# A change to a kernel

A Trainium2 kernel in raw Bass. Each change is traced through the code before it is run; then its result is given, and at the end why.

## The inputs

From the reference program:

~~~python
kernel_name = 'mk_audio_tower_d1_tok_audfeat768_r4_c40f69'
~~~

The reference program's inputs, by name, type and shape:

~~~text
x: float32 [64, 256, 192]
L0_tok_Wq: float32 [8, 16]
L0_tok_bq: float32 [8]
L0_tok_Wkv: float32 [16, 16]
L0_tok_bkv: float32 [8]
L0_attn_Wq: float32 [192, 768]
L0_attn_Wk: float32 [192, 192]
L0_attn_Wv: float32 [192, 192]
L0_attn_Wo: float32 [768, 192]
L0_ffn_in_weight: float32 [768, 192]
L0_ffn_in_bias: float32 [768]
L0_ffn_out_weight: float32 [768, 192]
~~~

## The kernel

This version passes the check below. Parts that the changes do not touch are left out, as marked.

~~~python
from contextlib import ExitStack
import numpy as np
import concourse.bass as bass
from concourse import mybir
ALU = mybir.AluOpType
ACT = mybir.ActivationFunctionType
F32 = mybir.dt.float32
F32R = mybir.dt.float32r
BF16 = mybir.dt.bfloat16
AX_X = mybir.AxisListType.X
P = 128
D = 192
D2 = D - P
DP = 2 * P
T = 16
T2 = T // 2
NH, NKV, HD = 12, 3, 64
REP = NH // NKV
DQ, DKV = NH * HD, NKV * HD
BANKW = 384
HALF = HD // 2
HID = 768
NM = HID // P
SCALE = float(np.float32((HD * 4 / 12) ** -0.5))
TOK_SCALE = float(np.float32(1.0) / np.sqrt(np.float32(D)))
EPS = 1e-5
NEG = -1e30
def const_tables():
    inv = (1.0 / np.power(np.float32(10000.0), np.arange(0, HD, 2, dtype=np.float32) / np.float32(HD))).astype(np.float32)
    fr = np.outer(np.arange(P, dtype=np.float32), inv).astype(np.float32)
    cos, sin = np.cos(fr).astype(np.float32), np.sin(fr).astype(np.float32)
    row = np.arange(P)
    blk = (row[:, None] // T2 == row[None, :] // T2)
    return {
        "ident": np.eye(P, dtype=np.float32),
        "rope_c": np.concatenate([cos, cos], 1),
        "rope_s": np.concatenate([sin, -sin], 1),
        "score_mask": np.where(blk, 0.0, NEG).astype(np.float32),
        "block_ones": (row[:, None] // T == np.arange(P // 2)[None, :] // T2).astype(np.float32),
        "head_sel": np.repeat(np.eye(NH, dtype=np.float32), P, axis=1),
    }
def program(nc, x, w_tok, b_tok, bq_row, w_att1, w_att2, wo, w_in1, w_in2, b_in, w_out,
            c_ident, c_rope_c, c_rope_s, c_mask, c_blk, c_sel, out):
    NSEQ = x.shape[0]
    NP = NSEQ // 2
    with ExitStack() as ctx:
        def sb(name, shape, dt=F32):
            return ctx.enter_context(nc.sbuf_tensor(name, shape, dt))
        def sem(name):
            return ctx.enter_context(nc.semaphore(name))
        RING = [ctx.enter_context(nc.psum_tensor(f"ring{a}", [P, 1536], F32)) for a in range(2)]
        B6 = ctx.enter_context(nc.psum_tensor("bank6", [P, 512], F32))
        B7 = ctx.enter_context(nc.psum_tensor("bank7", [P, 512], F32))
        ident, rope_c, rope_s = sb("ident", [P, P]), sb("rope_c", [P, HD]), sb("rope_s", [P, HD])
        smask, blk = sb("smask", [P, P]), sb("blk", [P, P // 2])
        sel_f, sel = sb("sel_f", [NH, NH * P]), sb("sel", [P, NH * P], BF16)
        half_neg = sb("half_neg", [P, 2])
        wrep = sb("wrep", [P, 3, T2])
        bd_qk, bd_v = sb("bd_qk", [P, P]), sb("bd_v", [P, P // 2])
        bqk_row, bias_rows = sb("bqk_row", [P, DP]), sb("bias_rows", [P, 2])
        bias_sc = sb("bias_sc", [P, 1])
        w_raw1, w_raw2 = sb("w_raw1", [P, 1152]), sb("w_raw2", [P, 1152])
        WH1, WL1, W2S = (sb(n, [P, 1152], F32R) for n in ("WH1", "WL1", "W2S"))
        wo_sb = sb("wo_sb", [P, NM, D])
        win_raw = sb("win_raw", [P, 2 * HID])
        FH1, FL1, F2S = (sb(n, [P, HID], F32R) for n in ("FH1", "FL1", "F2S"))
        b_hid, wout_sb = sb("b_hid", [P, NM]), sb("wout_sb", [P, NM, D])
        x_sb = sb("x_sb", [P, 2, 2, D])
        qkT1, qkT2 = sb("qkT1", [P, 2, DP]), sb("qkT2", [D2, 2, DP])
        t_s, t_e, t_a, t_aT = (sb(n, [P, 2, P]) for n in ("t_s", "t_e", "t_a", "t_aT"))
        t_max, t_neg, t_sum, t_rs = (sb(n, [P, 2]) for n in ("t_max", "t_neg", "t_sum", "t_rs"))
        t_v, h_next, h_cur = (sb(n, [P, 2, D]) for n in ("t_v", "h_next", "h_cur"))
        st1, mv1, ve1, rs1 = sb("st1", [P, 2, 6]), sb("mv1", [P, 2, 2]), sb("ve1", [P, 2]), sb("rs1", [P, 2])
        xn = sb("xn", [P, 2, DP])
        XH, XL = sb("XH", [P, 2, DP], F32R), sb("XL", [P, 2, DP], F32R)
        rot_c, rot_s = sb("rot_c", [P, 2, DQ + DKV]), sb("rot_s", [P, 2, DQ + DKV])
        q_tok, k_tok = sb("q_tok", [P, 2, DQ]), sb("k_tok", [P, 2, NKV, 2, HD])
        QH, QL = sb("QH", [P, 2, DQ], F32R), sb("QL", [P, 2, DQ], F32R)
        KH, KL = sb("KH", [P, 2, NKV, 2 * P], F32R), sb("KL", [P, 2, NKV, 2 * P], F32R)
        m_q, negmT = sb("m_q", [P, 2, NH]), sb("negmT", [P, 2, P], BF16)
        E = sb("E", [P, 2, NKV, 512])
        v1 = sb("v1", [P, 2, NKV, HD + 1])
        rden, O_sb, OT = sb("rden", [P, 2, 2, 6]), sb("O_sb", [P, 2, DQ]), sb("OT", [P, 2, DQ])
        h2 = sb("h2", [P, 2, D])
        st2, mv2, ve2, rs2 = sb("st2", [P, 2, 6]), sb("mv2", [P, 2, 2]), sb("ve2", [P, 2]), sb("rs2", [P, 2])
        hn = sb("hn", [P, 2, DP])
        HH, HL = sb("HH", [P, 2, 2, P], F32R), sb("HL", [P, 2, 2, P], F32R)
        G, out_sb = sb("G", [P, NM, 2 * P]), sb("out_sb", [P, 2, D])
        s_const, s_w1, s_w2, s_w3 = sem("s_const"), sem("s_w1"), sem("s_w2"), sem("s_w3")
        s_scaled, s_bd, s_split, s_zero, s_sel = (
            sem(n) for n in ("s_scaled", "s_bd", "s_split", "s_zero", "s_sel"))
        pool_passed, dve_passed = sem("pool_passed"), sem("dve_passed")
# ... lines 93 to 95 left out
        t_exp, t_rcp, t_norm = sem("t_exp"), sem("t_rcp"), sem("t_norm")
        aT_out, v_out, h_out = sem("aT_out"), sem("v_out"), sem("h_out")
        ln1_st, ln1_mv, ln1_ve, ln1_rs, xn_out = (
            sem(n) for n in ("ln1_st", "ln1_mv", "ln1_ve", "ln1_rs", "xn_out"))
        h_kept = sem("h_kept")
        xT_mm, XH_out, XL_out = sem("xT_mm"), sem("XH_out"), sem("XL_out")
        qkv_mm = sem("qkv_mm")
        rot_out = sem("rot_out")
        v1_out, q_out = sem("v1_out"), sem("q_out")
        qT_mm, QH_out, KH_out, QL_out = (sem(n) for n in ("qT_mm", "QH_out", "KH_out", "QL_out"))
        mx_mm, m_out, mT_mm, negm_out = (sem(n) for n in ("mx_mm", "m_out", "mT_mm", "negm_out"))
        st_mm, exp_out = sem("st_mm"), sem("exp_out")
        pv_mm, rden_out, O_out, oT_mm, OT_out = (sem(n) for n in ("pv_mm", "rden_out", "O_out", "oT_mm", "OT_out"))
        y_mm, h2_out = sem("y_mm"), sem("h2_out")
        ln2_st, ln2_mv, ln2_ve, ln2_rs, hn_out = (
            sem(n) for n in ("ln2_st", "ln2_mv", "ln2_ve", "ln2_rs", "hn_out"))
        hT_mm, HH_out, HL_out = sem("hT_mm"), sem("HH_out"), sem("HL_out")
        hid_mm = sem("hid_mm")
        gelu_out = sem("gelu_out")
        ffn_mm, res_out, stored = sem("ffn_mm"), sem("res_out"), sem("stored")
        x_dram = x.rearrange("s (i r) d -> s r i d", i=2)
        block = ctx.enter_context(nc.Block())
        def need(eng, s, value):
            if not isinstance(value, int) or value > 0:
                eng.wait_ge(s, value)
        def wait_apart(eng, passed, *waits):
            for s, v in waits:
                need(eng, s, v)
            eng.sem_inc(passed, 1)
        def run(eng, step):
# ... lines 126 to 128 left out
            with eng.Fori(2, NP - 1) as p:
                step(p, True, True, True)
            step(NP - 1, True, False, True)
            step(NP, False, False, True)
        @block.sync
        def _(sp):
            for dst, src in ((ident, c_ident), (blk, c_blk), (smask, c_mask), (rope_c, c_rope_c),
                             (rope_s, c_rope_s), (sel_f, c_sel)):
                sp.dma_start(dst[:], src).then_inc(s_const, 16)
            for dst, src in ((wrep[:].rearrange("p j s -> p (j s)"), w_tok), (bias_rows[:], b_tok),
                             (bqk_row[:, 0:P], bq_row)):
                sp.dma_start(dst, src).then_inc(s_w1, 16)
            def step(p, att, tok, ffn):
                if tok:
                    n = p + 1
                    need(sp, h_mm, n)
                    for a in range(2):
                        sp.dma_start(x_sb[:, :, a, :], x_dram[bass.ds(2 * n + a, 1)].rearrange("o r i d -> (o r) i d")
                                     ).then_inc(x_loaded, 16)
                if ffn:
                    n = p - 1
                    sp.wait_ge(res_out, n + 1)
                    sp.dma_start(out[bass.ds(2 * n, 2)].rearrange("a r d -> r a d"), out_sb[:]).then_inc(stored, 16)
            step(-1, False, True, False)
            step(0, True, True, False)
            step(1, True, True, True)
            with sp.Fori(2, NP - 1) as p:
                step(p, True, True, True)
            step(NP - 1, True, False, True)
            step(NP, False, False, True)
            sp.wait_ge(stored, 16 * NP)
        @block.scalar
        def _(act):
            for dst, src in ((w_raw1, w_att1), (w_raw2, w_att2)):
                act.dma_start(dst[:], src).then_inc(s_w2, 16)
            for dst, src in ((win_raw[:, 0:HID], w_in1), (win_raw[:, HID:2 * HID], w_in2), (b_hid[:], b_in),
                             (wo_sb[:], wo.rearrange("(m r) d -> r m d", r=P)),
                             (wout_sb[:], w_out.rearrange("(m r) d -> r m d", r=P))):
# ... lines 167 to 181 stand in the diff
                        act.wait_ge(hid_mm, 3 * (p - 1) + m // 2 + 1)
                        bank = (B7, B6, B7)[m // 2]
                        nc.scalar.activation(G[:, m, :], bank[:, (m % 2) * DP:(m % 2 + 1) * DP], ACT.Gelu,
                                             bias=b_hid[:, m:m + 1]).then_inc(gelu_out, 1)
# ... lines 186 to 215 stand in the diff
                    act.wait_ge(h_mm, n + 1)
# ... lines 217 to 226 stand in the diff
            nc.gpsimd.memset(half_neg[:], -0.5).then_inc(s_zero, 1)
            nc.gpsimd.memset(v1[:, :, :, HD:HD + 1], 1.0).then_inc(s_zero, 1)
            for zeroed in (KH[:], KL[:]):
# ... lines 230 to 245 stand in the diff
                            pool.wait_ge(rot_out, 6 * p + 3 * a + b + 1)
                            if b < 2:
                                c = slice(b * BANKW, (b + 1) * BANKW)
                                nc.gpsimd.tensor_tensor(q_tok[:, a, c], rot_c[:, a, c], rot_s[:, a, c],
                                                        ALU.add).then_inc(q_out, 1)
                            else:
                                c = slice(DQ, DQ + DKV)
# ... lines 253 to 282 stand in the diff
            dve.wait_ge(s_const, 16 * 6)
            dve.wait_ge(s_w1, 16 * 3)
            nc.vector.tensor_scalar(wrep[:, 0, :], wrep[:, 0, :], TOK_SCALE, None, ALU.mult).then_inc(s_scaled, 1)
            nc.vector.tensor_scalar(bias_sc[:], bias_rows[:, 0:1], TOK_SCALE, None, ALU.mult).then_inc(s_scaled, 1)
            nc.vector.tensor_scalar(bqk_row[:, 0:P], bqk_row[:, 0:P], TOK_SCALE, None, ALU.mult).then_inc(s_scaled, 1)
            nc.vector.memset(bqk_row[:, P:DP], 0.0).then_inc(s_scaled, 1)
            dve.wait_ge(s_scaled, 4)
            blk_v = blk[:].rearrange("p (b s) -> p b s", s=T2)
            for j, dst in ((0, bd_qk[:, 0:P // 2]), (1, bd_qk[:, P // 2:P]), (2, bd_v[:])):
                nc.vector.tensor_tensor(dst.rearrange("p (b s) -> p b s", s=T2), blk_v,
                                        wrep[:, j:j + 1, :].broadcast_to([P, 8, T2]), ALU.mult).then_inc(s_bd, 1)
            dve.wait_ge(s_zero, 6)
            nc.vector.tensor_copy(sel[0:NH], sel_f[:]).then_inc(s_sel, 1)
            dve.wait_ge(s_w2, 16 * 2)
            nc.vector.tensor_copy(WH1[:], w_raw1[:]).then_inc(s_split, 1)
            nc.vector.tensor_copy(W2S[:], w_raw2[:]).then_inc(s_split, 1)
            dve.wait_ge(s_split, 2)
            nc.vector.tensor_tensor(WL1[:], w_raw1[:], WH1[:].bitcast(F32), ALU.subtract).then_inc(s_split, 1)
            nc.vector.tensor_tensor(W2S[D2:P, :], w_raw2[D2:P, :], W2S[D2:P, :].bitcast(F32),
                                    ALU.subtract).then_inc(s_split, 1)
            dve.wait_ge(s_w3, 16 * 5)
            nc.vector.tensor_copy(FH1[:], win_raw[:, 0:HID]).then_inc(s_split, 1)
            nc.vector.tensor_copy(F2S[:], win_raw[:, HID:2 * HID]).then_inc(s_split, 1)
            dve.wait_ge(s_split, 6)
            nc.vector.tensor_tensor(FL1[:], win_raw[:, 0:HID], FH1[:].bitcast(F32), ALU.subtract).then_inc(s_split, 1)
            nc.vector.tensor_tensor(F2S[D2:P, :], win_raw[D2:P, HID:2 * HID], F2S[D2:P, :].bitcast(F32),
                                    ALU.subtract).then_inc(s_split, 1)
            def stats(src, st, mv, a, s_st, s_mv, done):
# ... lines 311 to 365 stand in the diff
                        dve.wait_ge(s_bd, 3)
                    nc.vector.tensor_tensor(qkT1[:], B6[:].rearrange("p (a c) -> p a c", a=2),
                                            bqk_row[:].rearrange("p (o c) -> p o c", o=1).broadcast_to([P, 2, DP]), ALU.add)
                    nc.vector.tensor_tensor(qkT2[:], B7[0:D2, :].rearrange("p (a c) -> p a c", a=2),
# ... lines 370 to 383 stand in the diff
                                            smask[:].rearrange("p (o c) -> p o c", o=1).broadcast_to([P, 2, P]),
# ... lines 385 to 407 stand in the diff
                        nc.vector.tensor_tensor(h2[:, a, :], RING[a][:, 1024:1024 + D], h_cur[:, a, :],
# ... lines 409 to 414 stand in the diff
            def group(out_ap, terms):
                for i, (lhsT, rhs) in enumerate(terms):
                    last = nc.tensor.matmul(out_ap, lhsT, rhs, start=(i == 0), stop=(i == len(terms) - 1))
                return last
            pe.wait_ge(s_const, 16 * 6)
            pe.wait_ge(s_w3, 16 * 5)
            pe.wait_ge(s_split, 8)
            pe.wait_ge(s_bd, 3)
# ... lines 423 to 485 stand in the diff
                            nc.tensor.matmul(dst, x_sb[:, i, a, 0:P], bd_qk[:], start=True, stop=True)
# ... lines 487 to 502 stand in the diff
                        last = nc.tensor.matmul(B6[i * D2:(i + 1) * D2, 0:2 * D], bd_v[:],
                                                x_sb[:, i].rearrange("p a d -> p (a d)"), start=True, stop=True)
                    last.then_inc(v_mm, 1)
                    for a in range(2):
                        last = group(B7[:, a * P:(a + 1) * P], (
# ... lines 508 to 546 stand in the diff
                    for i in range(2):
                        nc.tensor.matmul(B6[i * D2:(i + 1) * D2, 0:2 * D], bd_qk[:, 0:P // 2],
                                         x_sb[:, i].rearrange("p a d -> p (a d)"), start=True, stop=False,
                                         skip_group_check=True)
                    for a in range(2):
                        last = nc.tensor.matmul(B6[:, a * D:(a + 1) * D], t_aT[:, a, :], t_v[:, a, :],
# ... lines 553 to 563 stand in the diff
                              [(OT[:, a, t * P:(t + 1) * P], wo_sb[:, t, :]) for t in range(6)]).then_inc(y_mm, 1)
            run(pe, step)
def laid_out(x, tok_Wq, tok_bq, tok_Wkv, tok_bkv, Wq, Wk, Wv, Wo, in_weight, in_bias, out_weight):
    w_att = np.concatenate([Wq, Wk, Wv], axis=1)
    w_in = in_weight.T
    return {
        "x": x,
        "w_tok": np.tile(np.concatenate([tok_Wq.T, tok_Wkv.T], axis=1), (P // T, 1)),
        "b_tok": np.tile(np.stack([tok_bq, tok_bkv], axis=1), (P // T2, 1)),
        "bq_row": np.tile(tok_bq[None, :], (P, P // T2)),
        "w_att1": w_att[0:P], "w_att2": np.concatenate([w_att[P:D], w_att[P:D]], axis=0),
        "wo": Wo,
        "w_in1": w_in[0:P], "w_in2": np.concatenate([w_in[P:D], w_in[P:D]], axis=0),
        "b_in": in_bias.reshape(NM, P).T,
        "w_out": out_weight,
    }
_INS = ["x", "L0_tok_Wq", "L0_tok_bq", "L0_tok_Wkv", "L0_tok_bkv", "L0_attn_Wq", "L0_attn_Wk", "L0_attn_Wv",
        "L0_attn_Wo", "L0_ffn_in_weight", "L0_ffn_in_bias", "L0_ffn_out_weight"]
def kernel(**inputs):
    import numpy as _np
    import concourse.bacc as _bacc
    from concourse import mybir as _mybir
    from concourse.bass_utils import run_bass_kernel_spmd as _run
# ... lines 587 to 597 left out
~~~

## The check

Each version is built for the chip and then run in the instruction-level simulator with its race detector on. The run must end, and the outputs must be finite and agree with the reference within bounds. A version can fail by a data race, a semaphore race, a deadlock, NaN or inf, wrong values, a read of memory that it has not written, or a refusal by the build. The simulator fills memory that was never written with NaN and refuses most reads of bytes that still belong to an earlier tile. The race detector takes semaphore waits and drains, with what follows from them, as order. Queue order serves between TensorE's matmuls and transposes, except in the row-tile case below; on another engine it does not order a compute instruction's write after an earlier compute instruction's read, whatever the distance. It also counts as data races, when nothing orders them, two engines on one PSUM bank and 32-partition quadrant, reads included; two matmuls from different row tiles of one tiling mode into one bank and quadrant; and two Pool instructions in which different Q7 cores both read or both write the same 16 partitions, the cores being counted from each operand's start partition. A wait on an engine's compute instruction covers its earlier compute instructions. Most reads of SBUF or PSUM bytes last written under another tensor's name are refused, padding included.

## Change 1, to the kernel above

~~~diff
--- before.py
+++ after.py
@@ -167,15 +167,9 @@
                 act.dma_start(dst, src).then_inc(s_w3, 16)
             def step(p, att, tok, ffn):
                 n = p + 1
-                if att:
-                    for a in range(2):
-                        act.wait_ge(xT_mm, 2 * p + a + 1)
-                        need(act, qkv_mm, 6 * (p - 1) + 3 * a + 3)
-                        nc.scalar.copy(XH[:, a, :], RING[a][:, 0:DP]).then_inc(XH_out, 1)
                 if ffn:
                     act.wait_ge(hT_mm, p)
                     nc.scalar.copy(HH[:].rearrange("p c a t -> p (c a t)"), B6[:]).then_inc(HH_out, 1)
-                if ffn:
                     if isinstance(p, int) and p == 1:
                         act.wait_ge(s_w3, 16 * 5)
                     for m in range(NM):
@@ -186,30 +180,33 @@
                 if att:
                     for a in range(2):
                         act.wait_ge(qT_mm, 2 * p + a + 1)
-                        need(act, st_mm, 6 * (p - 1) + 3 * a + 3)
+                        nc.scalar.copy(QH[:, a, :], RING[a][:, 0:DQ]).then_inc(QH_out, 1)
                         if isinstance(p, int) and p == 0 and a == 0:
                             act.wait_ge(s_zero, 6)
                         for k in range(2):
                             rows = slice(k * HD, (k + 1) * HD)
                             nc.scalar.copy(KH[rows, a, :, k * P:(k + 1) * P], RING[a][rows, 1024:1024 + 2 * DKV].rearrange(
                                 "p (g t) -> p g t", g=NKV)).then_inc(KH_out, 1)
-                        nc.scalar.copy(QH[:, a, :], RING[a][:, 0:DQ]).then_inc(QH_out, 1)
                 if tok:
                     act.wait_ge(v_mm, n + 1)
                     if isinstance(p, int) and p == -1:
                         act.wait_ge(s_w1, 16 * 3)
                     nc.scalar.activation(t_v[:], B6[:, 0:2 * D].rearrange("p (a d) -> p a d", a=2), ACT.Identity,
                                          bias=bias_rows[:, 1:2]).then_inc(v_out, 1)
+                def score_exp(a, g):
+                    act.wait_ge(st_mm, 6 * p + 3 * a + g + 1)
+                    nc.scalar.activation(E[:, a, g, :], RING[a][:, 512 * g:512 * (g + 1)], ACT.Exp,
+                                         scale=SCALE).then_inc(exp_out, 1)
+                if att:
+                    score_exp(0, 0)
+                if tok:
                     act.wait_ge(s_neg, n + 1)
                     for a in range(2):
                         nc.scalar.activation(t_e[:, a, :], t_s[:, a, :], ACT.Exp, bias=t_neg[:, a:a + 1],
                                              accum_out=t_sum[:, a:a + 1]).then_inc(t_exp, 1)
                 if att:
-                    for a in range(2):
-                        for g in range(NKV):
-                            act.wait_ge(st_mm, 6 * p + 3 * a + g + 1)
-                            nc.scalar.activation(E[:, a, g, :], RING[a][:, 512 * g:512 * (g + 1)], ACT.Exp,
-                                                 scale=SCALE).then_inc(exp_out, 1)
+                    for a, g in ((0, 1), (0, 2), (1, 0), (1, 1), (1, 2)):
+                        score_exp(a, g)
                 if tok:
                     act.wait_ge(aT_mm, n + 1)
                     nc.scalar.copy(t_aT[:].rearrange("p a c -> p (a c)"), B7[:, 0:DP]).then_inc(aT_out, 1)
@@ -217,10 +214,16 @@
                     need(act, h_kept, n)
                     nc.scalar.activation(h_next[:], B6[:, 0:2 * D].rearrange("p (a d) -> p a d", a=2), ACT.Identity,
                                          bias=bias_sc[:, 0:1]).then_inc(h_out, 1)
-                if att:
-                    for a in range(2):
-                        act.wait_ge(oT_mm, 2 * p + a + 1)
-                        nc.scalar.copy(OT[:, a, :], RING[a][:, 0:DQ]).then_inc(OT_out, 1)
+                def o_turned(a):
+                    act.wait_ge(oT_mm, 2 * p + a + 1)
+                    nc.scalar.copy(OT[:, a, :], RING[a][:, 0:DQ]).then_inc(OT_out, 1)
+                if att:
+                    o_turned(0)
+                if tok:
+                    act.wait_ge(xT_mm, n + 1)
+                    nc.scalar.copy(XH[:].rearrange("p a c -> p (a c)"), B7[:]).then_inc(XH_out, 1)
+                if att:
+                    o_turned(1)
             run(act, step)
         @block.gpsimd
         def _(pool):
@@ -230,16 +233,9 @@
                 nc.gpsimd.memset(zeroed.bitcast(F32), 0.0).then_inc(s_zero, 1)
             for zeroed in (negmT[:], sel[:]):
                 nc.gpsimd.memset(zeroed, 0.0).then_inc(s_zero, 1)
-            def normalise(src, mean_var, ve, rs, dst, a):
-                nc.gpsimd.tensor_scalar(dst[:, a, 0:D], src[:, a, :], mean_var[:, a, 0:1], rs[:, a:a + 1],
-                                        ALU.subtract, ALU.mult)
-                return nc.gpsimd.tensor_scalar(dst[:, a, D:DP], src[:, a, P:D], mean_var[:, a, 0:1], rs[:, a:a + 1],
-                                               ALU.subtract, ALU.mult)
             def step(p, att, tok, ffn):
                 n = p + 1
                 if att:
-                    wait_apart(pool, pool_passed, (h2_out, 2 * p))
-                    nc.gpsimd.tensor_copy(h_cur[:], h_next[:]).then_inc(h_kept, 1)
                     for a in range(2):
                         need(pool, qT_mm, 2 * (p - 1) + a + 1)
                         for b in range(3):
@@ -253,30 +249,22 @@
                                 kc, ks = (r[:, a, c].rearrange("p (g o d) -> p g o d", g=NKV, o=1)
                                           .broadcast_to([P, NKV, 2, HD]) for r in (rot_c, rot_s))
                                 nc.gpsimd.tensor_tensor(k_tok[:, a], kc, ks, ALU.add).then_inc(q_out, 1)
+                    wait_apart(pool, pool_passed, (h2_out, 2 * p))
+                    nc.gpsimd.tensor_copy(h_cur[:], h_next[:]).then_inc(h_kept, 1)
                 if tok:
                     wait_apart(pool, pool_passed, (s_max, n + 1))
                     nc.gpsimd.tensor_scalar(t_neg[:], t_max[:], -1.0, None, ALU.mult).then_inc(s_neg, 1)
-                    wait_apart(pool, pool_passed, (t_rcp, n + 1))
-                    for a in range(2):
-                        nc.gpsimd.tensor_scalar(t_a[:, a, :], t_e[:, a, :], t_rs[:, a:a + 1], None,
-                                                ALU.mult).then_inc(t_norm, 1)
                     wait_apart(pool, pool_passed, (ln1_mv, 2 * n + 2))
                     nc.gpsimd.tensor_scalar(ve1[:], mv1[:, :, 1], EPS, None, ALU.add).then_inc(ln1_ve, 1)
                     pool.wait_ge(ln1_ve, n + 1)
                     nc.gpsimd.tensor_tensor(rs1[:], ve1[:], half_neg[:], ALU.pow).then_inc(ln1_rs, 1)
-                    wait_apart(pool, pool_passed, (ln1_rs, n + 1), (xT_mm, 2 * n))
-                    for a in range(2):
-                        normalise(h_next, mv1, ve1, rs1, xn, a).then_inc(xn_out, 1)
-                if att:
-                    need(pool, hT_mm, p)
+                if att:
                     for a in range(2):
                         wait_apart(pool, pool_passed, (ln2_mv, 2 * p + a + 1))
                         nc.gpsimd.tensor_scalar(ve2[:, a:a + 1], mv2[:, a, 1:2], EPS, None, ALU.add).then_inc(ln2_ve, 1)
                         pool.wait_ge(ln2_ve, 2 * p + a + 1)
                         nc.gpsimd.tensor_tensor(rs2[:, a:a + 1], ve2[:, a:a + 1], half_neg[:, 0:1],
                                                 ALU.pow).then_inc(ln2_rs, 1)
-                        wait_apart(pool, pool_passed, (ln2_rs, 2 * p + a + 1))
-                        normalise(h2, mv2, ve2, rs2, hn, a).then_inc(hn_out, 1)
             run(pool, step)
         @block.vector
         def _(dve):
@@ -311,55 +299,78 @@
                 nc.vector.bn_stats(st[:, a, :], src[:, a, :]).then_inc(s_st, 1)
                 wait_apart(dve, dve_passed, (s_st, done))
                 nc.vector.bn_aggr(mv[:, a, :], st[:, a, :]).then_inc(s_mv, 1)
+            def normalise(src, mean_var, rs, dst, a):
+                nc.vector.tensor_scalar(dst[:, a, 0:D], src[:, a, :], mean_var[:, a, 0:1], rs[:, a:a + 1],
+                                        ALU.subtract, ALU.mult)
+                return nc.vector.tensor_scalar(dst[:, a, D:DP], src[:, a, P:D], mean_var[:, a, 0:1], rs[:, a:a + 1],
+                                               ALU.subtract, ALU.mult)
             def step(p, att, tok, ffn):
                 n = p + 1
-                if att:
-                    for a in range(2):
-                        dve.wait_ge(XH_out, 2 * p + a + 1)
-                        nc.vector.tensor_tensor(XL[:, a, :], RING[a][:, 0:DP], XH[:, a, :].bitcast(F32),
-                                                ALU.subtract).then_inc(XL_out, 1)
+                def rotate(a):
+                    need(dve, q_out, 6 * (p - 1) + 3 * a + 3)
+                    for b in range(3):
+                        heads = 6 if b < 2 else NKV
+                        src = RING[a][:, 512 * b:512 * b + heads * HD]
+                        c = slice(b * BANKW, b * BANKW + heads * HD)
+                        dve.wait_ge(qkv_mm, 6 * p + 3 * a + b + 1)
+                        cos = rope_c[:].rearrange("p (o d) -> p o d", o=1).broadcast_to([P, heads, HD])
+                        sin = rope_s[:].rearrange("p (o t d) -> p o t d", o=1, t=2).broadcast_to([P, heads, 2, HALF])
+                        nc.vector.tensor_tensor(rot_c[:, a, c].rearrange("p (h d) -> p h d", d=HD),
+                                                src.rearrange("p (h d) -> p h d", d=HD), cos, ALU.mult)
+                        nc.vector.tensor_tensor(rot_s[:, a, c].rearrange("p (h t d) -> p h t d", t=2, d=HALF),
+                                                src.rearrange("p (h t d) -> p h t d", t=2, d=HALF)[:, :, ::-1, :],
+                                                sin, ALU.mult).then_inc(rot_out, 1)
+                    need(dve, pv_mm, 2 * (p - 1) + a + 1)
+                    if isinstance(p, int) and p == 0 and a == 0:
+                        dve.wait_ge(s_zero, 6)
+                    nc.vector.tensor_copy(v1[:, a, :, 0:HD], RING[a][:, 1024 + DKV:1024 + 2 * DKV].rearrange(
+                        "p (g d) -> p g d", g=NKV)).then_inc(v1_out, 1)
+                def key_max(a):
+                    dve.wait_ge(mx_mm, 2 * p + a + 1)
+                    nc.vector.reduce_max(m_q[:, a, :], RING[a][:].rearrange("p (h k) -> p h k", k=P),
+                                         AX_X).then_inc(m_out, 1)
+                def minus_max(a):
+                    dve.wait_ge(mT_mm, 2 * p + a + 1)
+                    nc.vector.tensor_scalar(negmT[0:NH, a, :], RING[a][0:NH, 0:P], -1.0, None,
+                                            ALU.mult).then_inc(negm_out, 1)
+                def o_normalised(a):
+                    o_ps = RING[a][:, 0:1024].rearrange("p (b c) -> p b c", b=2)[:, :, 0:6 * (HD + 1)].rearrange(
+                        "p b (h e) -> p b h e", e=HD + 1)
+                    dve.wait_ge(pv_mm, 2 * p + a + 1)
+                    nc.vector.reciprocal(rden[:, a], o_ps[:, :, :, HD]).then_inc(rden_out, 1)
+                    dve.wait_ge(rden_out, 2 * p + a + 1)
+                    nc.vector.tensor_tensor(O_sb[:, a, :].rearrange("p (b h d) -> p b h d", b=2, h=6),
+                                            o_ps[:, :, :, 0:HD],
+                                            rden[:, a].rearrange("p b (h o) -> p b h o", o=1).broadcast_to([P, 2, 6, HD]),
+                                            ALU.mult).then_inc(O_out, 1)
+                if att:
+                    rotate(0)
                 if ffn:
                     dve.wait_ge(HH_out, p)
                     nc.vector.tensor_tensor(HL[:].rearrange("p c a t -> p (c a t)"), B6[:],
                                             HH[:].rearrange("p c a t -> p (c a t)").bitcast(F32),
                                             ALU.subtract).then_inc(HL_out, 1)
                 if att:
-                    for a in range(2):
-                        need(dve, q_out, 6 * (p - 1) + 3 * a + 3)
-                        for b in range(3):
-                            heads = 6 if b < 2 else NKV
-                            src = RING[a][:, 512 * b:512 * b + heads * HD]
-                            c = slice(b * BANKW, b * BANKW + heads * HD)
-                            dve.wait_ge(qkv_mm, 6 * p + 3 * a + b + 1)
-                            cos = rope_c[:].rearrange("p (o d) -> p o d", o=1).broadcast_to([P, heads, HD])
-                            sin = rope_s[:].rearrange("p (o t d) -> p o t d", o=1, t=2).broadcast_to([P, heads, 2, HALF])
-                            nc.vector.tensor_tensor(rot_c[:, a, c].rearrange("p (h d) -> p h d", d=HD),
-                                                    src.rearrange("p (h d) -> p h d", d=HD), cos, ALU.mult)
-                            nc.vector.tensor_tensor(rot_s[:, a, c].rearrange("p (h t d) -> p h t d", t=2, d=HALF),
-                                                    src.rearrange("p (h t d) -> p h t d", t=2, d=HALF)[:, :, ::-1, :],
-                                                    sin, ALU.mult).then_inc(rot_out, 1)
-                        need(dve, pv_mm, 2 * (p - 1) + a + 1)
-                        if isinstance(p, int) and p == 0 and a == 0:
-                            dve.wait_ge(s_zero, 6)
-                        nc.vector.tensor_copy(v1[:, a, :, 0:HD], RING[a][:, 1024 + DKV:1024 + 2 * DKV].rearrange(
-                            "p (g d) -> p g d", g=NKV)).then_inc(v1_out, 1)
-                    for a in range(2):
+                    rotate(1)
+                    for a in range(2):
+                        dve.wait_ge(QH_out, 2 * p + a + 1)
+                        nc.vector.tensor_tensor(QL[:, a, :], RING[a][:, 0:DQ], QH[:, a, :].bitcast(F32),
+                                                ALU.subtract)
                         dve.wait_ge(KH_out, 4 * p + 2 * a + 2)
-                        if isinstance(p, int) and p == 0 and a == 0:
-                            dve.wait_ge(s_zero, 6)
                         for k in range(2):
                             rows = slice(k * HD, (k + 1) * HD)
-                            nc.vector.tensor_tensor(KL[rows, a, :, k * P:(k + 1) * P],
-                                                    RING[a][rows, 1024:1024 + 2 * DKV].rearrange("p (g t) -> p g t", g=NKV),
-                                                    KH[rows, a, :, k * P:(k + 1) * P].bitcast(F32), ALU.subtract)
-                        dve.wait_ge(QH_out, 2 * p + a + 1)
-                        nc.vector.tensor_tensor(QL[:, a, :], RING[a][:, 0:DQ], QH[:, a, :].bitcast(F32),
-                                                ALU.subtract).then_inc(QL_out, 1)
+                            last = nc.vector.tensor_tensor(
+                                KL[rows, a, :, k * P:(k + 1) * P],
+                                RING[a][rows, 1024:1024 + 2 * DKV].rearrange("p (g t) -> p g t", g=NKV),
+                                KH[rows, a, :, k * P:(k + 1) * P].bitcast(F32), ALU.subtract)
+                        last.then_inc(QL_out, 1)
                 if ffn:
                     dve.wait_ge(ffn_mm, 2 * p)
                     need(dve, stored, 16 * (p - 1))
                     nc.vector.tensor_tensor(out_sb[:], B6[:, 0:2 * D].rearrange("p (a d) -> p a d", a=2), h2[:],
                                             ALU.add).then_inc(res_out, 1)
+                if att:
+                    key_max(0)
                 if tok:
                     dve.wait_ge(qkT_mm, n + 1)
                     if isinstance(p, int) and p == -1:
@@ -370,14 +381,8 @@
                                             bqk_row[0:D2, :].rearrange("p (o c) -> p o c", o=1).broadcast_to([D2, 2, DP]),
                                             ALU.add).then_inc(qkT_out, 1)
                 if att:
-                    for a in range(2):
-                        dve.wait_ge(mx_mm, 2 * p + a + 1)
-                        nc.vector.reduce_max(m_q[:, a, :], RING[a][:].rearrange("p (h k) -> p h k", k=P),
-                                             AX_X).then_inc(m_out, 1)
-                    for a in range(2):
-                        dve.wait_ge(mT_mm, 2 * p + a + 1)
-                        nc.vector.tensor_scalar(negmT[0:NH, a, :], RING[a][0:NH, 0:P], -1.0, None,
-                                                ALU.mult).then_inc(negm_out, 1)
+                    minus_max(0)
+                    key_max(1)
                 if tok:
                     dve.wait_ge(s_mm, n + 1)
                     nc.vector.tensor_tensor(t_s[:], B7[:, 0:DP].rearrange("p (a c) -> p a c", a=2),
@@ -385,23 +390,32 @@
                                             ALU.add).then_inc(s_masked, 1)
                     dve.wait_ge(s_masked, n + 1)
                     nc.vector.reduce_max(t_max[:], t_s[:], AX_X).then_inc(s_max, 1)
+                if att:
+                    minus_max(1)
+                if tok:
                     dve.wait_ge(t_exp, 2 * n + 2)
                     nc.vector.reciprocal(t_rs[:], t_sum[:]).then_inc(t_rcp, 1)
-                if att:
-                    for a in range(2):
-                        o_ps = RING[a][:, 0:1024].rearrange("p (b c) -> p b c", b=2)[:, :, 0:6 * (HD + 1)].rearrange(
-                            "p b (h e) -> p b h e", e=HD + 1)
-                        dve.wait_ge(pv_mm, 2 * p + a + 1)
-                        nc.vector.reciprocal(rden[:, a], o_ps[:, :, :, HD]).then_inc(rden_out, 1)
-                        dve.wait_ge(rden_out, 2 * p + a + 1)
-                        nc.vector.tensor_tensor(O_sb[:, a, :].rearrange("p (b h d) -> p b h d", b=2, h=6),
-                                                o_ps[:, :, :, 0:HD],
-                                                rden[:, a].rearrange("p b (h o) -> p b h o", o=1).broadcast_to([P, 2, 6, HD]),
-                                                ALU.mult).then_inc(O_out, 1)
+                    dve.wait_ge(t_rcp, n + 1)
+                    for a in range(2):
+                        nc.vector.tensor_scalar(t_a[:, a, :], t_e[:, a, :], t_rs[:, a:a + 1], None,
+                                                ALU.mult).then_inc(t_norm, 1)
+                if att:
+                    o_normalised(0)
                 if tok:
                     dve.wait_ge(h_out, n + 1)
                     for a in range(2):
                         stats(h_next, st1, mv1, a, ln1_st, ln1_mv, 2 * n + a + 1)
+                    dve.wait_ge(ln1_rs, n + 1)
+                    need(dve, xT_mm, n)
+                    for a in range(2):
+                        normalise(h_next, mv1, rs1, xn, a).then_inc(xn_out, 1)
+                if att:
+                    o_normalised(1)
+                if tok:
+                    dve.wait_ge(XH_out, n + 1)
+                    nc.vector.tensor_tensor(XL[:].rearrange("p a c -> p (a c)"), B7[:],
+                                            XH[:].rearrange("p a c -> p (a c)").bitcast(F32),
+                                            ALU.subtract).then_inc(XL_out, 1)
                 if att:
                     for a in range(2):
                         dve.wait_ge(y_mm, 2 * p + a + 1)
@@ -409,6 +423,9 @@
                                                 ALU.add).then_inc(h2_out, 1)
                         dve.wait_ge(h2_out, 2 * p + a + 1)
                         stats(h2, st2, mv2, a, ln2_st, ln2_mv, 2 * p + a + 1)
+                        dve.wait_ge(ln2_rs, 2 * p + a + 1)
+                        need(dve, hT_mm, p)
+                        normalise(h2, mv2, rs2, hn, a).then_inc(hn_out, 1)
             run(dve, step)
         @block.tensor
         def _(pe):
@@ -423,63 +440,111 @@
             pe.wait_ge(s_sel, 1)
             def step(p, att, tok, ffn):
                 n = p + 1
-                if att:
-                    for a in range(2):
-                        pe.wait_ge(xn_out, 2 * p + a + 1)
-                        need(pe, h2_out, 2 * (p - 1) + a + 1)
-                        nc.tensor.transpose(RING[a][:, 0:P], xn[:, a, 0:P], ident[:])
-                        nc.tensor.transpose(RING[a][:, P:DP], xn[:, a, P:DP], ident[:]).then_inc(xT_mm, 1)
+                toks_done = NP if isinstance(p, int) and p == NP else p + 1
+                def qkv(a):
+                    need(pe, h2_out, 2 * (p - 1) + a + 1)
+                    x1h, x2h, x1l, x2l = XH[:, a, 0:P], XH[:, a, P:DP], XL[:, a, 0:P], XL[:, a, P:DP]
+                    for b in range(3):
+                        c = slice(b * BANKW, (b + 1) * BANKW)
+                        group(RING[a][:, 512 * b:512 * b + BANKW],
+                              ((x1h, WH1[:, c]), (x1h, WL1[:, c]), (x1l, WH1[:, c]),
+                               (x2h, W2S[:, c]), (x2l, W2S[:, c]))).then_inc(qkv_mm, 1)
+                def qk_turned(a):
+                    pe.wait_ge(q_out, 6 * p + 3 * a + 3)
+                    pe.wait_ge(v1_out, 2 * p + a + 1)
+                    for t in range(6):
+                        nc.tensor.transpose(RING[a][:, t * P:(t + 1) * P], q_tok[:, a, t * P:(t + 1) * P], ident[:])
+                    for g in range(NKV):
+                        last = nc.tensor.transpose(RING[a][:, 1024 + g * P:1024 + (g + 1) * P],
+                                                   k_tok[:, a, g].rearrange("p o d -> p (o d)"), ident[:])
+                    last.then_inc(qT_mm, 1)
+                def ffn_second(a):
+                    pe.wait_ge(gelu_out, 6 * p)
+                    group(B6[:, a * D:(a + 1) * D],
+                          [(G[:, m, a * P:(a + 1) * P], wout_sb[:, m, :]) for m in range(NM)]).then_inc(ffn_mm, 1)
+                def scores_for_max(a):
+                    pe.wait_ge(QL_out, 2 * p + a + 1)
+                    for t in range(6):
+                        last = nc.tensor.matmul(RING[a][:, t * DP:(t + 1) * DP], QH[:, a, t * P:(t + 1) * P],
+                                                KH[:, a, t // 2, :], start=True, stop=True)
+                    last.then_inc(mx_mm, 1)
+                def max_turned(a):
+                    pe.wait_ge(m_out, 2 * p + a + 1)
+                    nc.tensor.transpose(RING[a][0:NH, 0:P], m_q[:, a, :], ident[:]).then_inc(mT_mm, 1)
+                def scores(a):
+                    pe.wait_ge(negm_out, 2 * p + a + 1)
+                    for g in range(NKV):
+                        for odd in range(2):
+                            base = 512 * g + odd * DP
+                            kh, kl = (k[:, a, g, odd * P:(odd + 1) * P] for k in (KH, KL))
+                            qh, ql = (q[:, a, g * DP:(g + 1) * DP] for q in (QH, QL))
+                            for i, (lhsT, rhs) in enumerate(((kh, qh), (kl, qh), (kh, ql))):
+                                nc.tensor.matmul(RING[a][:, base:base + DP], lhsT, rhs, start=(i == 0), stop=(i == 2))
+                            for t in range(2):
+                                h = REP * g + 2 * t + odd
+                                last = nc.tensor.matmul(RING[a][:, base + t * P:base + (t + 1) * P],
+                                                        sel[:, h * P:(h + 1) * P], negmT[:, a, :],
+                                                        start=False, stop=True, skip_group_check=True)
+                        last.then_inc(st_mm, 1)
+                def probs_v(a):
+                    for h in range(NH):
+                        g, pos = h // REP, (h % 2) * 2 + (h % REP) // 2
+                        if h % REP == 0:
+                            pe.wait_ge(exp_out, 6 * p + 3 * a + g + 1)
+                        col = 512 * (h // 6) + (h % 6) * (HD + 1)
+                        last = nc.tensor.matmul(RING[a][:, col:col + HD + 1], E[:, a, g, pos * P:(pos + 1) * P],
+                                                v1[:, a, g, :], start=True, stop=True)
+                    last.then_inc(pv_mm, 1)
+                def o_turned(a):
+                    pe.wait_ge(O_out, 2 * p + a + 1)
+                    for t in range(6):
+                        last = nc.tensor.transpose(RING[a][:, t * P:(t + 1) * P], O_sb[:, a, t * P:(t + 1) * P], ident[:])
+                    last.then_inc(oT_mm, 1)
+                if att:
+                    pe.wait_ge(XH_out, p + 1)
+                    pe.wait_ge(XL_out, p + 1)
+                    qkv(0)
                 if ffn:
                     pe.wait_ge(hn_out, 2 * p)
-                    need(pe, h_out, NP if isinstance(p, int) and p >= NP - 1 else p + 1)
+                    pe.wait_ge(h_out, toks_done)
                     for c in range(2):
                         for a in range(2):
                             last = nc.tensor.transpose(B6[:, (2 * c + a) * P:(2 * c + a + 1) * P],
                                                        hn[:, a, c * P:(c + 1) * P], ident[:])
                     last.then_inc(hT_mm, 1)
                 if att:
-                    for a in range(2):
-                        pe.wait_ge(XH_out, 2 * p + a + 1)
-                        pe.wait_ge(XL_out, 2 * p + a + 1)
-                        x1h, x2h, x1l, x2l = XH[:, a, 0:P], XH[:, a, P:DP], XL[:, a, 0:P], XL[:, a, P:DP]
-                        for b in range(3):
-                            c = slice(b * BANKW, (b + 1) * BANKW)
-                            group(RING[a][:, 512 * b:512 * b + BANKW],
-                                  ((x1h, WH1[:, c]), (x1h, WL1[:, c]), (x1l, WH1[:, c]),
-                                   (x2h, W2S[:, c]), (x2l, W2S[:, c]))).then_inc(qkv_mm, 1)
+                    qkv(1)
                 if ffn:
                     pe.wait_ge(HH_out, p)
                     pe.wait_ge(HL_out, p)
                     for j, bank in enumerate((B7, B6, B7)):
                         if j == 0:
-                            need(pe, aT_out, NP if isinstance(p, int) and p >= NP - 1 else p + 1)
+                            pe.wait_ge(XL_out, toks_done)
                         if j == 2:
                             pe.wait_ge(gelu_out, 6 * (p - 1) + 2)
                         for m in (2 * j, 2 * j + 1):
                             c = slice(m * P, (m + 1) * P)
                             h1h, h2h = (HH[:, k].rearrange("p a t -> p (a t)") for k in range(2))
-                            h1l, h2l = HL[:, 0].rearrange("p a t -> p (a t)"), HL[:, 1].rearrange("p a t -> p (a t)")
+                            h1l, h2l = (HL[:, k].rearrange("p a t -> p (a t)") for k in range(2))
                             last = group(bank[:, (m % 2) * DP:(m % 2 + 1) * DP],
                                          ((FH1[:, c], h1h), (FH1[:, c], h1l), (FL1[:, c], h1h),
                                           (F2S[:, c], h2h), (F2S[:, c], h2l)))
                         last.then_inc(hid_mm, 1)
-                for a in range(2):
-                    if att:
-                        pe.wait_ge(q_out, 6 * p + 3 * a + 3)
-                        pe.wait_ge(v1_out, 2 * p + a + 1)
-                        for t in range(6):
-                            nc.tensor.transpose(RING[a][:, t * P:(t + 1) * P], q_tok[:, a, t * P:(t + 1) * P], ident[:])
-                        for g in range(NKV):
-                            last = nc.tensor.transpose(RING[a][:, 1024 + g * P:1024 + (g + 1) * P],
-                                                       k_tok[:, a, g].rearrange("p o d -> p (o d)"), ident[:])
-                        last.then_inc(qT_mm, 1)
-                    if ffn:
-                        pe.wait_ge(gelu_out, 6 * p)
-                        group(B6[:, a * D:(a + 1) * D],
-                              [(G[:, m, a * P:(a + 1) * P], wout_sb[:, m, :]) for m in range(NM)]).then_inc(ffn_mm, 1)
+                if att:
+                    qk_turned(0)
+                if ffn:
+                    ffn_second(0)
+                if att:
+                    qk_turned(1)
+                if ffn:
+                    ffn_second(1)
+                if att:
+                    scores_for_max(0)
                 if tok:
                     pe.wait_ge(x_loaded, 32 * (n + 1))
                     need(pe, res_out, n - 1)
+                    if isinstance(p, int) and p >= 0:
+                        need(pe, XL_out, n)
                     for a in range(2):
                         for i in range(2):
                             dst = B6[:, a * DP:(a + 1) * DP].rearrange("p (k i c) -> p k i c", k=2, i=2)[:, :, i, :]
@@ -487,16 +552,11 @@
                     for i in range(2):
                         for a in range(2):
                             dst = B7[0:D2, a * DP:(a + 1) * DP].rearrange("p (k i c) -> p k i c", k=2, i=2)[:, :, i, :]
-                            last = nc.tensor.matmul(dst, x_sb[:, i, a, P:D],
-                                                    bd_qk[:], start=True, stop=True)
+                            last = nc.tensor.matmul(dst, x_sb[:, i, a, P:D], bd_qk[:], start=True, stop=True)
                     last.then_inc(qkT_mm, 1)
                 if att:
-                    for a in range(2):
-                        pe.wait_ge(QL_out, 2 * p + a + 1)
-                        for t in range(6):
-                            last = nc.tensor.matmul(RING[a][:, t * DP:(t + 1) * DP], QH[:, a, t * P:(t + 1) * P],
-                                                    KH[:, a, t // 2, :], start=True, stop=True)
-                        last.then_inc(mx_mm, 1)
+                    scores_for_max(1)
+                    max_turned(0)
                 if tok:
                     pe.wait_ge(qkT_out, n + 1)
                     for i in range(2):
@@ -508,39 +568,16 @@
                             (qkT1[:, a, 0:P], qkT1[:, a, P:DP]), (qkT2[:, a, 0:P], qkT2[:, a, P:DP])))
                     last.then_inc(s_mm, 1)
                 if att:
-                    for a in range(2):
-                        pe.wait_ge(m_out, 2 * p + a + 1)
-                        nc.tensor.transpose(RING[a][0:NH, 0:P], m_q[:, a, :], ident[:]).then_inc(mT_mm, 1)
-                    for a in range(2):
-                        pe.wait_ge(negm_out, 2 * p + a + 1)
-                        for g in range(NKV):
-                            for odd in range(2):
-                                base = 512 * g + odd * DP
-                                kh, kl = (k[:, a, g, odd * P:(odd + 1) * P] for k in (KH, KL))
-                                qh, ql = (q[:, a, g * DP:(g + 1) * DP] for q in (QH, QL))
-                                for i, (lhsT, rhs) in enumerate(((kh, qh), (kl, qh), (kh, ql))):
-                                    nc.tensor.matmul(RING[a][:, base:base + DP], lhsT, rhs, start=(i == 0), stop=(i == 2))
-                                for t in range(2):
-                                    h = REP * g + 2 * t + odd
-                                    last = nc.tensor.matmul(RING[a][:, base + t * P:base + (t + 1) * P],
-                                                            sel[:, h * P:(h + 1) * P], negmT[:, a, :],
-                                                            start=False, stop=True, skip_group_check=True)
-                            last.then_inc(st_mm, 1)
+                    scores(0)
+                    max_turned(1)
+                    scores(1)
                 if tok:
                     for a in range(2):
                         pe.wait_ge(t_norm, 2 * n + a + 1)
                         last = nc.tensor.transpose(B7[:, a * P:(a + 1) * P], t_a[:, a, :], ident[:])
                     last.then_inc(aT_mm, 1)
                 if att:
-                    for a in range(2):
-                        for h in range(NH):
-                            g, pos = h // REP, (h % 2) * 2 + (h % REP) // 2
-                            if h % REP == 0:
-                                pe.wait_ge(exp_out, 6 * p + 3 * a + g + 1)
-                            col = 512 * (h // 6) + (h % 6) * (HD + 1)
-                            last = nc.tensor.matmul(RING[a][:, col:col + HD + 1], E[:, a, g, pos * P:(pos + 1) * P],
-                                                    v1[:, a, g, :], start=True, stop=True)
-                        last.then_inc(pv_mm, 1)
+                    probs_v(0)
                 if tok:
                     pe.wait_ge(v_out, n + 1)
                     pe.wait_ge(aT_out, n + 1)
@@ -553,11 +590,16 @@
                                                 start=False, stop=True, skip_group_check=True)
                     last.then_inc(h_mm, 1)
                 if att:
-                    for a in range(2):
-                        pe.wait_ge(O_out, 2 * p + a + 1)
-                        for t in range(6):
-                            last = nc.tensor.transpose(RING[a][:, t * P:(t + 1) * P], O_sb[:, a, t * P:(t + 1) * P], ident[:])
-                        last.then_inc(oT_mm, 1)
+                    probs_v(1)
+                    o_turned(0)
+                if tok:
+                    for a in range(2):
+                        pe.wait_ge(xn_out, 2 * n + a + 1)
+                        nc.tensor.transpose(B7[:, a * DP:a * DP + P], xn[:, a, 0:P], ident[:])
+                        last = nc.tensor.transpose(B7[:, a * DP + P:(a + 1) * DP], xn[:, a, P:DP], ident[:])
+                    last.then_inc(xT_mm, 1)
+                if att:
+                    o_turned(1)
                     for a in range(2):
                         pe.wait_ge(OT_out, 2 * p + a + 1)
                         group(RING[a][:, 1024:1024 + D],
~~~

### Trace

1. The hunks, in order.
 - ACT: the XH copy moves from RING[a] at the step start to B7 after o_turned(0). The `st_mm` wait before KH goes. QH is copied before KH. score_exp(0,0) moves ahead of t_e.
 - Pool: normalise and t_a leave. The `h_cur` copy (`h_kept`) moves from before the q/k adds to after them.
 - DVE: gains t_a, xn and hn. Rotate, key_max, minus_max and o_normalised are interleaved per a. XL reads B7.
 - PE: functions per a. xT goes to B7 under tok. `toks_done` guards B6 and B7.

2. ACT KH/QH: does losing `need(act, st_mm, 6 * (p - 1) + 3 * a + 3)` expose the readers? ACT still waits `qT_mm, 2 * p + a + 1`. PE issues that transpose after scores(a) of step p-1, and a wait on a PE instruction covers its earlier ones. DVE's reads of QH and KH for QL/KL reached PE through `QL_out`. Closed.

3. B7 and XH. PE transposes xn into B7[:, 0:512] after `aT_out` n+1 (waited on before h_mm), so ACT's read of B7[:, 0:256] is over. ACT waits `xT_mm, n + 1`, one increment per tok step: p=-1 gives 1, p=0 gives 2. XH is copied, then DVE waits `XH_out, n + 1`, so ACT and DVE take turns on the bank. The next B7 writer at p=1 is the hidden product, waiting `XL_out, toks_done` = 2. At p=0 ffn is false and the tok matmuls wait `XL_out` n = 1. At p=NP toks_done = NP, the number of tok steps -1..NP-2. Closed by those counts.

4. B6. The hT transposes wait `h_out, toks_done`, so the h_next copy has been read. The tok matmuls wait `res_out` n-1 = p. At p=0 that value is 0, but `XL_out` 1 follows xn, which follows h_out 1. Closed.

5. Could the new interleaving deadlock? Full step p.
 - PE: qkv(0), hT, qkv(1), hidden, qk_turned(0), ffn_second(0), qk_turned(1), ffn_second(1), max scores(0), tok q/k, max scores(1), max_turned(0), v and s, scores(0), max_turned(1), scores(1), aT, probs(0), h, probs(1), o_turned(0), xT, o_turned(1), y.
 - DVE: rotate(0), HL, rotate(1), QL, res, key_max(0), qkT, minus_max(0), key_max(1), t_s, minus_max(1), t_a, o_normalised(0), ln1 and xn, o_normalised(1), XL, h2/hn.
 - `mT_mm` for a=0 needs max scores(1), which needs only QL_out and the PE matmuls ahead of it. `s_mm` needs qkT_out, issued earlier by DVE. scores(1) needs negm_out 2p+2, whose predecessor t_s needs s_mm, already issued. t_a needs `t_exp`, which needs Pool's s_neg after s_max. xn precedes o_normalised(1), and PE's probs(1) precedes o_turned(0) and xT.
 - ACT's o_turned(0) wants oT_mm 2p+1, ahead of xT on PE; o_turned(1) comes after XH. `need(dve, hT_mm, p)` was met earlier in step p. No cycle appears.

6. DVE reuse. Queue order does not order a write after an earlier read on DVE. res reads h2 and a later DVE instruction writes h2 in the same step; `dve.wait_ge(rden_out, 2 * p + a + 1)` lies between and covers the earlier read. xn's earlier readers are covered by `xT_mm` n, hn's by `hT_mm` p, t_a's by the PE chain ending in the current s_mm. mv2 and rs2 are rewritten only after waits that follow normalise. Closed.

7. Pool's `h_cur`. Old order: copy, then q/k adds. New order: q/k adds with `q_out`, then
 `wait_apart(pool, pool_passed, (h2_out, 2 * p))` and `nc.gpsimd.tensor_copy(h_cur[:], h_next[:]).then_inc(h_kept, 1)`.
 The reader is DVE's `h2[:, a, :], RING[a][:, 1024:1024 + D], h_cur[:, a, :]`, guarded by `dve.wait_ge(y_mm, 2 * p + a + 1)`. What orders the write before this read?

8. Middle trip, p=2, n=3. ACT does `need(act, h_kept, n)` = 3, the copy of step 2, before writing h_next with h_out. DVE waits `h_out, n + 1` under tok before reaching h2. The read is ordered. p=0 and p=1 also have tok true: h_kept 1 and 2. Closed for these.

9. Last attention trip, p=NP-1: `step(NP - 1, True, False, True)`, tok false. ACT's h_kept wait and DVE's h_out wait are both skipped. The y_mm chain is PE ← OT_out ← oT_mm ← O_out ← pv_mm ← exp_out ← st_mm ← ... ← qT_mm ← `q_out, 6 * p + 3 * a + 3`. The last q_out increment of this step, 6p+6, belongs to a Pool add that now stands before the copy. Formerly the copy stood before that add and was covered.

10. Is another edge available there? PE's `h_out, toks_done` is NP, an ACT instruction of step NP-2 that needed h_kept NP-1, the previous copy; this step's copy makes it NP. Pool's later instructions are ln2_ve and ln2_rs. DVE waits `ln2_rs, 2 * p + 1` only after h2 for a=0 has read h_cur[:, 0, :]. `pool_passed` is waited on by no printed line. For a=0, nothing printed orders Pool's write of h_cur against DVE's read. The a=1 read comes after ln2_rs 2p+1 and is ordered.

11. The copy's own waits point backwards, to h2_out 2p from step NP-2. In time the copy most likely lands well before y_mm, so values would probably be right; the detector, however, counts only waits and drains.

12. Weighing: banks, counts and the queue cycle hold. The one fault is the read of h_cur[:, 0, :] in step NP-1, unordered with the Pool copy on every schedule since no semaphore path exists. The forecast is a data race reported on h_cur between Pool and DVE.

Verdict before the run: it fails with a data race (chance of passing: 6 in 100).

### Result

The version failed with a data race.

~~~text
RaceCondition: Single-core race (core 0)
READ(h_cur) without proper synchronization with prior op WRITE(h_cur) which is Pool instruction #455, but this READ is only synchronized with Pool instructions through #454.
Prior Instruction I-539 :  PL TensorCopy out=[dt.float32@h_cur_set:[[384, 128], [1, 384]]] in=[dt.float32@h_next_set:[[384, 128], [1, 384]]]  update:S[h_kept]++1
Current Instruction I-1027 : DVE TensorTensor wait:S[y_mm]>=63 out=[dt.float32@h2_set:[[384, 128], [1, 192]]] in=[dt.float32@ring0_set+1024:[[1536, 128], [1, 192]], dt.float32@h_cur_set:[[384, 128], [1, 192]]] op=AluOpType.add  update:S[h2_out]++1
~~~

## Trying a fix

Steps 9 and 10 found this fault. y_mm>=63 is 2p+a+1 with p=31, a=0, the last attention trip; Pool #455 is that trip's h_cur copy, and coverage stops at #454. The read needs a DVE wait on h_kept p+1, which also keeps the adds first.

~~~diff
--- before.py
+++ after.py
@@ -419,4 +419,5 @@
                 if att:
                     for a in range(2):
+                        dve.wait_ge(h_kept, p + 1)
                         dve.wait_ge(y_mm, 2 * p + a + 1)
                         nc.vector.tensor_tensor(h2[:, a, :], RING[a][:, 1024:1024 + D], h_cur[:, a, :],
~~~

The copy of step p raises h_kept to p+1, so both reads of h_cur follow it, in the last trip too. The next increment waits for h2_out 2p+2, which follows these waits, so the count cannot race. The copy needs only h2_out 2p and this step's q/k adds, all earlier in DVE order, so no cycle arises. A second fault after the last trip's read remains possible but unlikely. Chance of passing: 91 in 100.

The patched version passed the check.

The run confirms that ordering the copy before both reads clears the check; the patched version was not run on a chip. It cures the fault and keeps the whole change. It gives up only the freedom of the last trip's copy to trail the read; elsewhere the wait repeats existing order. "all earlier in DVE order" is loose about the adds: they are Pool instructions, waiting for earlier `rot_out` and the previous step's `qT_mm`. One wait before the a loop would serve too.

## Why change 1 failed

The rule comes from the check: waits and drains, with what follows from them, make order, and a wait on an engine's compute instruction covers its earlier compute instructions, not its later ones. Before the change the copy stood ahead of the q/k adds, so the chain through `q_out` covered it, even in the step without `tok`.

The Trainium skill's architecture page calls unsynchronised access by independent engines a real hazard. A late copy would give stale rows, but the copy likely has a long head start; harm on a chip was not run.

The trace in hindsight. The forecast was right. Steps 9 and 10 decided it, and both hold: the message bears out the copy left just past the covered adds, and the a = 0 read that step 10 singled out. The counts of `h_kept`, 3 at p = 2 and NP for the last copy, recount correctly. The pass of the patched version, with one added line, settles the doubts about banks B6 and B7, the queue cycle and DVE reuse in steps 2 to 6, for the simulator only. Step 10 could speak only of printed lines for `pool_passed`; step 11's view that values would probably be right was a guess and was not run.

To carry over. When an instruction is moved later on its queue, past the increments that other engines wait for, check each reader of its output for a wait that still covers it, especially in peeled last steps where a flag drops other waits.
